# A change to a kernel

A Trainium2 kernel in Tile for eight cores. Each change is traced through the code before it is run; then its result is given, and at the end why.

## The inputs

From the reference program:

~~~python
kernel_name = 'mk_flamingo_gated_d1_seqx_r4_92b591'
~~~

The reference program's inputs, by name, type and shape, before any split over the cores:

~~~text
x: bfloat16 [8, 100, 1024]
ctx_4096: bfloat16 [8, 361, 1024]
g_xattn: bfloat16 [1]
g_ffn: bfloat16 [1]
L0_ffn_W_gate: bfloat16 [1024, 8]
L0_ffn_b_gate: bfloat16 [8]
L0_ffn_W_e: bfloat16 [8, 1024, 1024]
L0_ffn_b_e: bfloat16 [8, 1024]
~~~

## The kernel

This version passes the check below.

~~~python
from concourse import bass, mybir
from concourse.libnrt import get_dma_mask_from_physical, logical_to_physical_core_id, PhysicalAddress
from concourse.kernels.custom_comms.operand import DstId, remote_transfer
BF = mybir.dt.bfloat16
F32 = mybir.dt.float32
ALU = mybir.AluOpType
ACT = mybir.ActivationFunctionType
AX = mybir.AxisListType
ALL = ("core_a", "core_b", "hbm")
NT = 100
NK = 361
D = 1024
NE = 8
C = 64
KC = D // 128
KT = ((0, 128), (128, 128), (256, 105))
EPS = 1e-5
HH = D // 2
QS = ((0, 256), (256, 256))
EORD = (0, 2, 4, 6, 1, 3, 5, 7)
EARLY = 6
def input_shard_spec():
    return {
        "x": (ALL, None, None),
        "ctx_4096": (ALL, None, None),
        "L0_ffn_W_e": (None, None, "hbm"),
        "L0_ffn_b_e": (None, "hbm"),
    }
def _bits(mask, n, skip=0):
    e = [i for i in range(16) if mask >> i & 1][skip:skip + n]
    assert len(e) == n
    return sum(1 << i for i in e)
class Peers:
    def __init__(self, arm):
        self.rank = arm.logical % NE
        base = arm.logical - self.rank
        self.me = arm.pa
        self.pa = []
        for r in range(NE):
            ph = logical_to_physical_core_id(base + r, arm.pa.node_id, trn_type="TRN2")
            self.pa.append(PhysicalAddress.from_phys(ph))
        assert self.pa[self.rank].phys == arm.pa.phys, (self.pa[self.rank].phys, arm.pa.phys)
    def mask(self, r):
        return get_dma_mask_from_physical(self.me.phys, self.pa[r].phys)
    def id(self, r):
        return DstId(rid=self.pa[r].rid, pnc=self.pa[r].pnc)
def kernel(tc, ins, outs):
    nc = tc.nc
    x, ctx = ins["x"], ins["ctx_4096"]
    Wg, bg = ins["L0_ffn_W_gate"], ins["L0_ffn_b_gate"]
    We, be = ins["L0_ffn_W_e"], ins["L0_ffn_b_e"]
    gx, gf = ins["g_xattn"], ins["g_ffn"]
    out = outs[0]
    with (
        tc.sbuf_pool(name="sb", bufs=1) as sb,
        tc.psum_pool(name="ps", bufs=1) as ps,
    ):
        def T(shape, dt, name):
            return sb.tile(shape, dt, name=name)
        def pm(name="m"):
            return ps.tile([128, 512], F32, tag="m", bufs=5, name=name)
        def pt(shape, name="t", dt=BF):
            return ps.tile(shape, dt, tag="t", bufs=3, name=name)
        xn_m = T([NT, D], BF, "xn_m")
        pk_m = T([NT, 2, NE], BF, "pk_m")
        x1h = T([NT, 2, HH], F32, "x1h")
        og = [T([NT, 4, 2, 2, w], BF, f"og{q}") for q, (o, w) in enumerate(QS)]
        with tc.collective(
            replica_groups=[list(range(NE))],
            shared_outs=[xn_m[:], pk_m[:], x1h[:]] + [g[:] for g in og], sems=3 + 2 * len(QS),
        ) as cc:
            s_xn, s_pk, s_x1 = cc.sems[0:3]
            s_g = [cc.sems[3 + 2 * q:5 + 2 * q] for q in range(len(QS))]
            with tc.manual_schedule(engines={mybir.EngineType.PE, mybir.EngineType.Activation, mybir.EngineType.DVE, mybir.EngineType.SP}):
                x_sb = T([NT, D], BF, "x_sb")
                ctx_sb = T([128, 3, D + 18], BF, "ctx_sb")
                w_sb = T([128, NE, KC, HH], BF, "w_sb")
                wg_sb = T([128, KC, 9], BF, "wg_sb")
                b_sb = T([128, NE, HH], BF, "b_sb")
                be_sb = T([NE, HH], BF, "be_sb")
                sm = T([128, 16], BF, "sm")
                gate = T([1, 16], BF, "gate")
                ones = T([128, 512], BF, "ones")
                pk = T([NT, 2, NE], BF, "pk")
                wt = T([128, 1], F32, "wt")
                nc.vector.memset(wt[:], 0.0)
                nc.vector.memset(ones[:], 1.0)
                nc.vector.memset(wg_sb[:, :, 8:9], 1.0)
                nc.scalar.activation(wt[:], wt[:], ACT.Exp)
                nc.sync.dma_start(out=ctx_sb[:, 0, 0:D], in_=ctx[0, 0:128, :])
                nc.scalar.dma_start(out=x_sb[:], in_=x[0])
                for t, (o, n) in enumerate(KT):
                    if t:
                        nc.sync.dma_start(out=ctx_sb[:n, t, 0:D], in_=ctx[0, o:o + n, :])
                nc.sync.dma_start(out=wg_sb[:, :, 0:8], in_=Wg[:, :].rearrange("(p k) e -> p k e", k=KC))
                nc.sync.dma_start(out=sm[:, 0:1], in_=gx[:].unsqueeze(0).broadcast_to([128, 1]))
                nc.sync.dma_start(out=sm[:, 1:2], in_=gf[:].unsqueeze(0).broadcast_to([128, 1]))
                nc.sync.dma_start(out=sm[:, 8:16], in_=bg[:].unsqueeze(0).broadcast_to([128, NE]))
                def load_w(q, e):
                    o, w = QS[q]
                    nc.sync.dma_start(
                        out=w_sb[:, e, :, o:o + w], in_=We[e, :, o:o + w].rearrange("(p k) h -> p k h", k=KC)
                    )
                for e in EORD[:EARLY]:
                    load_w(0, e)
                def warm(n):
                    m = pm("warm")
                    for _ in range(n):
                        nc.tensor.matmul(m[:], ones[:, 0:128], ones[:], start=True, stop=True)
                ident = T([128, 128], BF, "ident")
                upper = T([128, 128], BF, "upper")
                iot = T([NT, NE, C], BF, "iot")
                nc.gpsimd.affine_select(ident[:], ones[:, 0:128], pattern=[[1, 128]], compare_op=ALU.is_equal, fill=0.0, base=0, channel_multiplier=-1)
                nc.gpsimd.affine_select(upper[:], ones[:, 0:128], pattern=[[1, 128]], compare_op=ALU.is_gt, fill=0.0, base=0, channel_multiplier=-1)
                mhalf = T([128, 1], F32, "mhalf")
                nc.gpsimd.memset(mhalf[:], -0.5)
                nc.gpsimd.iota(iot[:], pattern=[[0, NE], [1, C]], base=-128, channel_multiplier=0, allow_small_or_imprecise_dtypes=True)
                tieb = T([NT, NE], F32, "tieb")
                nc.gpsimd.iota(tieb[:], pattern=[[1, NE]], base=0, channel_multiplier=0, allow_small_or_imprecise_dtypes=True)
                ctxT = T([128, KC, 384], BF, "ctxT")
                nc.gpsimd.tensor_copy(ctxT[:, :, NK:NK + NE], wg_sb[:, :, 0:8])
                def rstd(var, name):
                    r = T([NT, 1], F32, name)
                    v = T([NT, 1], F32, name + "v")
                    nc.gpsimd.tensor_scalar(v[:], var, EPS, None, op0=ALU.add)
                    nc.gpsimd.tensor_tensor(r[:], v[:], mhalf[:NT], op=ALU.pow)
                    return r
                xT = T([128, KC, NT], BF, "xT")
                NS = NK + NE
                A, S = pm("A"), pm("S")
                def ctx_T(t):
                    o, n = KT[t]
                    cv = ctx_sb[:n, t, 0:D].rearrange("q (p k) -> q k p", k=KC)
                    tp = pt([128, KC, 128], "cTp")
                    for k in range(KC):
                        nc.tensor.transpose(tp[:, k, 0:n], cv[:, k], ident[:n, :n])
                    nc.scalar.copy(ctxT[:, 0:3, o:o + n], tp[:, 0:3, 0:n])
                    nc.vector.tensor_copy(ctxT[:, 3:8, o:o + n], tp[:, 3:8, 0:n])
                def row_sums(t):
                    o, n = KT[t]
                    for k in range(KC):
                        nc.tensor.matmul(S[:NT, o:o + n], ones[:, :NT], ctxT[:, k, o:o + n], start=(k == 0), stop=(k == KC - 1))
                warm(6)
                ctx_T(0)
                xv = x_sb[:].rearrange("q (p k) -> q k p", k=KC)
                tpx = pt([128, KC, NT], "xTp")
                for k in range(KC):
                    nc.tensor.transpose(tpx[:, k], xv[:, k], ident[:NT, :NT])
                nc.scalar.copy(xT[:, 0:3], tpx[:, 0:3])
                nc.vector.tensor_copy(xT[:, 3:8], tpx[:, 3:8])
                row_sums(0)
                ctx_T(1)
                for k in range(KC):
                    nc.tensor.matmul(S[:NT, 384:385], xT[:, k], ones[:, 0:1], start=(k == 0), stop=(k == KC - 1))
                nm = T([NT, 1], F32, "nm")
                nc.vector.tensor_scalar(nm[:], S[:NT, 384:385], -1.0 / D, None, op0=ALU.mult)
                ctx_T(2)
                row_sums(1)
                row_sums(2)
                nmS = T([NT, NK], F32, "nmS")
                nc.scalar.activation(nmS[:], S[:NT, 0:NK], ACT.Copy, scale=nm[:])
                st = T([NT, 2, 6], F32, "st")
                for h in range(2):
                    nc.vector.bn_stats(st[:, h], x_sb[:, 512 * h:512 * h + 512])
                mv = T([NT, 2], F32, "mv")
                nc.vector.bn_aggr(mv[:], st[:])
                rs = rstd(mv[:, 1:2], "rs")
                for k in range(KC):
                    nc.tensor.matmul(A[:NT, 0:NS], xT[:, k], ctxT[:, k, 0:NS], start=(k == 0), stop=(k == KC - 1))
                Ac = T([NT, NK], F32, "Ac")
                mx = T([NT, 1], F32, "mx")
                nc.vector.tensor_tensor_reduce(Ac[:], A[:NT, 0:NK], nmS[:], 1.0, -3.0e38, ALU.add, ALU.max, mx[:])
                nb = T([NT, 1], F32, "nb")
                nc.vector.scalar_tensor_tensor(nb[:], mx[:], -1.0, rs[:], op0=ALU.mult, op1=ALU.mult)
                P = T([NT, NK], BF, "P")
                Z = T([NT, 1], F32, "Z")
                nc.scalar.activation(P[:], Ac[:], ACT.Exp, bias=nb[:], scale=rs[:], accum_out=Z[:])
                G = pm("G")
                for k in range(KC):
                    nc.tensor.matmul(G[:NT, 40:48], ones[:, :NT], wg_sb[:, k, 0:8], start=(k == 0), stop=(k == KC - 1))
                for t, (o, n) in enumerate(KT):
                    for k in range(KC):
                        nc.tensor.matmul(G[:n, 12 * t:12 * t + 9], ctxT[:, k, o:o + n], wg_sb[:, k], start=(k == 0), stop=(k == KC - 1))
                warm(2)
                xw = T([NT, NE], F32, "xw")
                nc.vector.tensor_copy(xw[:], A[:NT, NK:NS])
                for t, (o, n) in enumerate(KT):
                    nc.vector.tensor_copy(ctx_sb[:n, t, D:D + 9], G[:n, 12 * t:12 * t + 9])
                    nc.vector.tensor_tensor(ctx_sb[:n, t, D + 9:D + 18], G[:n, 12 * t:12 * t + 9], ctx_sb[:n, t, D:D + 9], op=ALU.subtract)
                sw = T([NT, NE], F32, "sw")
                nc.vector.tensor_copy(sw[:], G[:NT, 40:48])
                th = T([128, 2], F32, "th")
                nc.scalar.activation(th[:], sm[:, 0:2], ACT.Tanh)
                t2h = T([128, 1], F32, "t2h")
                bb = T([NT, NE], F32, "bb")
                nc.vector.scalar_tensor_tensor(bb[:], tieb[:], -1e-6, sm[:NT, 8:16], op0=ALU.mult, op1=ALU.add)
                nc.vector.tensor_scalar(t2h[:], th[:, 1:2], 0.5, None, op0=ALU.mult)
                PT = T([128, 3, NT], BF, "PT")
                tp = pt([128, 3, NT], "PTp")
                for t, (o, n) in enumerate(KT):
                    nc.tensor.transpose(tp[:n, t], P[:, o:o + n], ident[:NT, :NT])
                nc.scalar.copy(PT[:, 0:1], tp[:, 0:1])
                nc.vector.tensor_copy(PT[:, 1:2], tp[:, 1:2])
                nc.vector.tensor_copy(PT[:KT[2][1], 2], tp[:KT[2][1], 2])
                tz = T([NT, 1], F32, "tz")
                nc.vector.reciprocal(tz[:], Z[:])
                nc.vector.tensor_tensor(tz[:], tz[:], th[:NT, 0:1], op=ALU.mult)
                tzd = T([NT, 1], F32, "tzd")
                nc.vector.tensor_scalar(tzd[:], tz[:], 1.0 / D, None, op0=ALU.mult)
                x1 = T([NT, D], F32, "x1")
                sq = T([NT, D], BF, "sq")
                cps = [pm("c0"), pm("c1")]
                L = pm("L")
                for t, (o, n) in enumerate(KT):
                    for v in range(2):
                        nc.tensor.matmul(L[:NT, 0:9], PT[:n, t], ctx_sb[:n, t, D + 9 * v:D + 9 * v + 9], start=(t == 0 and v == 0), stop=(t == 2 and v == 1))
                for h in range(4):
                    for t, (o, n) in enumerate(KT):
                        nc.tensor.matmul(cps[h // 2][:NT, 256 * (h % 2):256 * (h % 2) + 256], PT[:n, t], ctx_sb[:n, t, 256 * h:256 * h + 256], start=(t == 0), stop=(t == 2))
                warm(8)
                nm2 = T([NT, 1], F32, "nm2")
                m2 = T([NT, 1], F32, "m2")
                nm32 = T([NT, 1], F32, "nm32")
                nc.vector.scalar_tensor_tensor(m2[:], L[:NT, 8:9], tzd[:], nm[:], op0=ALU.mult, op1=ALU.subtract)
                nc.vector.tensor_scalar(nm32[:], m2[:], -1.0 / 32, None, op0=ALU.mult)
                vs = T([NT, 4], F32, "vs")
                for h in range(4):
                    hs = slice(256 * h, 256 * h + 256)
                    nc.vector.scalar_tensor_tensor(x1[:, hs], cps[h // 2][:NT, 256 * (h % 2):256 * (h % 2) + 256], tz[:], x_sb[:, hs], op0=ALU.mult, op1=ALU.add)
                    nc.scalar.activation(sq[:, hs], x1[:, hs], ACT.Square, bias=nm32[:], scale=1.0 / 32, accum_out=vs[:, h:h + 1])
                u = T([NT, NE], F32, "u")
                nc.vector.scalar_tensor_tensor(u[:], L[:NT, 0:8], tz[:], xw[:], op0=ALU.mult, op1=ALU.add)
                nc.vector.tensor_scalar(nm2[:], m2[:], -1.0, None, op0=ALU.mult)
                u2 = T([NT, NE], F32, "u2")
                nc.vector.scalar_tensor_tensor(u2[:], sw[:], nm2[:], u[:], op0=ALU.mult, op1=ALU.add)
                var2 = T([NT, 1], F32, "var2")
                nc.vector.tensor_reduce(var2[:], vs[:], axis=AX.X, op=ALU.add)
                rs2 = rstd(var2[:], "rs2")
                nmr = T([NT, 1], F32, "nmr")
                nc.vector.tensor_tensor(nmr[:], nm2[:], rs2[:], op=ALU.mult)
                xn = T([NT, D], BF, "xn")
                nc.scalar.activation(xn[:, 0:384], x1[:, 0:384], ACT.Identity, bias=nmr[:], scale=rs2[:])
                nc.scalar.activation(xn[:, 384:768], x1[:, 384:768], ACT.Identity, bias=nmr[:], scale=rs2[:])
                lg = T([NT, NE], F32, "lg")
                nc.vector.scalar_tensor_tensor(lg[:], u2[:], rs2[:], bb[:], op0=ALU.mult, op1=ALU.add)
                t8 = T([NT, NE], F32, "t8")
                nc.vector.max(t8[:], lg[:])
                msk = pk[:, 1]
                nc.vector.tensor_scalar(msk, lg[:], t8[:, 1:2], None, op0=ALU.is_ge)
                nc.tensor.matmul(L[:NT, 16:24], upper[:NT, :NT], msk, start=True, stop=True)
                nc.vector.tensor_scalar(xn[:, 768:1024], x1[:, 768:1024], rs2[:], nmr[:], op0=ALU.mult, op1=ALU.add)
                pos = T([NT, NE], BF, "pos")
                nc.vector.scalar_tensor_tensor(pos[:], msk, -128.0, L[:NT, 16:24], op0=ALU.mult, op1=ALU.add)
                sel = [T([NT, NE, C], BF, "sel_o"), T([NT, NE, C], BF, "sel_m")]
                def make_sel(b, src, r):
                    v = lambda a: a.rearrange("q (j r) c -> q r j c", r=2)[:, r]
                    pr = src.rearrange("q (j r) -> q r j", r=2)[:, r]
                    nc.vector.tensor_tensor(v(sel[b][:]), v(iot[:]), pr.unsqueeze(2).broadcast_to([NT, 4, C]), op=ALU.is_equal)
                make_sel(0, pos[:], 0)
                pv = pk[:, 0].rearrange("q (j r) -> q j r", r=2)
                pov = pos[:].rearrange("q (j r) -> q j r", r=2)
                for r in range(2):
                    nc.vector.tensor_copy(pv[:, :, 1 - r], pov[:, :, r])
                make_sel(0, pos[:], 1)
                nc.sync.dma_start(out=gate[:], in_=pk[0:1, :, :].rearrange("q a e -> q (a e)"))
                nc.sync.dma_start(out=b_sb[:], in_=be[:, :].unsqueeze(0).broadcast_to([128, NE, HH]))
                nc.sync.dma_start(out=be_sb[:], in_=be[:, :])
                for e in EORD[EARLY:]:
                    load_w(0, e)
                for q in range(1, len(QS)):
                    for e in EORD:
                        load_w(q, e)
                for arm in tc.SwitchCoreId([mybir.EngineType.Pool], n=512):
                    p = Peers(arm)
                    mate, hb = p.rank ^ 1, p.rank % 2
                    lo8, hi8 = _bits(p.mask(mate), 8), _bits(p.mask(mate), 8, 8)
                    def snd(sem, trs):
                        cc.remote_dma_fused([
                            remote_transfer(dst_ids=[p.id(r)], dma_engine_mask=m, remote_sem=sem.sem, src=s, dst=d)
                            for r, m, s, d in trs
                        ])
                    snd(s_xn, [(mate, lo8 | hi8, xn[:], xn_m[:])])
                    snd(s_pk, [(mate, lo8 | hi8, pk[:], pk_m[:])])
                    snd(s_x1, [
                        (p.rank, lo8, x1[:, HH * hb:HH * hb + HH], x1h[:, 0]),
                        (mate, hi8, x1[:, HH * (1 - hb):HH * (1 - hb) + HH], x1h[:, 1]),
                    ])
                xs = T([128, NE, KC, 128], BF, "xs")
                selT = T([128, 2, 4, NT], BF, "selT")
                mT = T([NE, 2, NT], BF, "mT")
                def compact(b, g, kp):
                    src = (xn, xn_m)[b]
                    v = src[:].rearrange("q (p k) -> q k p", k=KC)
                    si = g if b == 0 else 1 - g
                    off = 64 * si
                    sv = sel[b][:].rearrange("q (j r) c -> q r j c", r=2)[:, si]
                    xv_ = xs[:].rearrange("p (j r) k c -> p r k j c", r=2)[:, g]
                    m = pm("xsp")
                    for kk in range(2):
                        nc.tensor.matmul(m[:, 256 * kk:256 * kk + 256], v[:, 2 * kp + kk], sv, start=True, stop=True)
                    d = xv_[:, 2 * kp:2 * kp + 2, :, off:off + 64]
                    s = m[:].rearrange("p (k j c) -> p k j c", k=2, j=4)
                    if kp % 2:
                        nc.vector.tensor_copy(d, s)
                    else:
                        nc.scalar.copy(d, s)
                def sel_T(b):
                    tp = pt([128, 5, NT], "selTp")
                    sv = sel[b][:].rearrange("q (j r) c -> q j (r c)", r=2)
                    for j in range(4):
                        nc.tensor.transpose(tp[:, j], sv[:, j], ident[:NT, :NT])
                    nc.tensor.transpose(tp[:NE, 4], msk if b == 0 else pk_m[:, 1], ident[:NT, :NT])
                    nc.scalar.copy(selT[:, b], tp[:, 0:4])
                    nc.scalar.copy(mT[:, b], tp[:NE, 4])
                z = T([128, 2, 4, HH], BF, "z")
                osb = [T([NT, 2, w], BF, f"osb{q}") for q, (o, w) in enumerate(QS)]
                def ffn(q, e):
                    o, w = QS[q]
                    m = pm("y")
                    for k in range(KC):
                        nc.tensor.matmul(m[:, 0:w], xs[:, e, k], w_sb[:, e, k, o:o + w], start=(k == 0), stop=(k == KC - 1))
                    for i in range(2):
                        b = i if e % 2 == 0 else 1 - i
                        r = slice(64 * i, 64 * i + 64)
                        nc.vector.scalar_tensor_tensor(
                            z[r, b, e // 2, o:o + w], b_sb[r, e, o:o + w], -1.0, m[r, 0:w], op0=ALU.mult, op1=ALU.max
                        )
                def combine(q):
                    o, w = QS[q]
                    for b in range(2):
                        m = pm("o")
                        nc.tensor.matmul(m[:NT, 0:w], mT[:, b], be_sb[:, o:o + w], start=True, stop=False)
                        for j in range(4):
                            nc.tensor.matmul(m[:NT, 0:w], selT[:, b, j], z[:, b, j, o:o + w], start=False, stop=(j == 3))
                        nc.vector.scalar_tensor_tensor(
                            osb[q][:, b], m[:NT, 0:w], t2h[:NT], x1h[:, b, o:o + w], op0=ALU.mult, op1=ALU.add
                        )
                for g in range(2):
                    for kp in range(4):
                        compact(0, g, kp)
                sel_T(0)
                cc.wait_inc(s_pk, 16, acquire=[pk_m[:]])
                cc.wait_inc(s_xn, 16, acquire=[xn_m[:]])
                for r in (1, 0):
                    make_sel(1, pk_m[:, 0], r)
                for kp in range(4):
                    compact(1, 0, kp)
                cc.wait_inc(s_x1, 16, acquire=[x1h[:]])
                ffn(0, EORD[0])
                compact(1, 1, 0)
                compact(1, 1, 1)
                ffn(0, EORD[1])
                compact(1, 1, 2)
                compact(1, 1, 3)
                ffn(0, EORD[2])
                sel_T(1)
                for e in EORD[3:]:
                    ffn(0, e)
                combine(0)
                for q in range(1, len(QS)):
                    for e in EORD:
                        ffn(q, e)
                    combine(q)
            for arm in tc.SwitchCoreId([mybir.EngineType.Pool, mybir.EngineType.SP], n=512):
                p = Peers(arm)
                hb, s4 = p.rank % 2, p.rank // 2
                m0 = p.mask(0)
                nb_ = bin(m0).count("1") // 2
                for q in range(len(QS)):
                    cc.remote_dma_fused([
                        remote_transfer(dst_ids=[p.id(0)], dma_engine_mask=_bits(m0, nb_, nb_ * b),
                                        remote_sem=s_g[q][p.rank // 4].sem, src=osb[q][:, b],
                                        dst=og[q][:, s4, b ^ hb, hb])
                        for b in range(2)
                    ])
                if p.rank == 0:
                    for q, (o, w) in enumerate(QS):
                        for dd, inc in ((0, 4 * 16), (1, 4 * 8)):
                            cc.wait_inc(s_g[q][dd], inc, acquire=[og[q][:, 2 * dd:2 * dd + 2]])
                            for hb_ in range(2):
                                nc.sync.dma_start(
                                    out=out[4 * dd:4 * dd + 4, :, HH * hb_ + o:HH * hb_ + o + w].rearrange("b q h -> q b h"),
                                    in_=og[q][:, 2 * dd:2 * dd + 2, :, hb_].rearrange("q s b h -> q (s b) h"),
                                )
~~~

## The check

Each version is built for the chip and then run in the instruction-level simulator with its race detector on. The run must end, and the outputs must be finite and agree with the reference within bounds. A version can fail by a data race, a semaphore race, a deadlock, NaN or inf, wrong values, a read of memory that it has not written, or a refusal by the build. The simulator fills memory that was never written with NaN and refuses most reads of bytes that still belong to an earlier tile. Tile gives a tile its slot at its first write; tiles of one tag take their slots in the order in which the code first writes them, while other ready work may be reordered; a deadlock over slots is found when the kernel is built.

## Change 1, to the kernel above

~~~diff
--- before.py
+++ after.py
@@ -18,7 +18,7 @@
 HH = D // 2
 QS = ((0, 256), (256, 256))
 EORD = (0, 2, 4, 6, 1, 3, 5, 7)
-EARLY = 6
+EARLY = 8
 def input_shard_spec():
     return {
         "x": (ALL, None, None),
@@ -64,13 +64,14 @@
         xn_m = T([NT, D], BF, "xn_m")
         pk_m = T([NT, 2, NE], BF, "pk_m")
         x1h = T([NT, 2, HH], F32, "x1h")
-        og = [T([NT, 4, 2, 2, w], BF, f"og{q}") for q, (o, w) in enumerate(QS)]
+        og = [[T([NT, 4, 2, w], BF, f"og{q}{b}") for b in range(2)] for q, (o, w) in enumerate(QS)]
         with tc.collective(
             replica_groups=[list(range(NE))],
-            shared_outs=[xn_m[:], pk_m[:], x1h[:]] + [g[:] for g in og], sems=3 + 2 * len(QS),
+            shared_outs=[xn_m[:], pk_m[:], x1h[:]] + [g[:] for gs in og for g in gs], sems=8,
         ) as cc:
             s_xn, s_pk, s_x1 = cc.sems[0:3]
-            s_g = [cc.sems[3 + 2 * q:5 + 2 * q] for q in range(len(QS))]
+            s_g0 = cc.sems[3]
+            s_g = [cc.sems[4:6], cc.sems[6:8]]
             with tc.manual_schedule(engines={mybir.EngineType.PE, mybir.EngineType.Activation, mybir.EngineType.DVE, mybir.EngineType.SP}):
                 x_sb = T([NT, D], BF, "x_sb")
                 ctx_sb = T([128, 3, D + 18], BF, "ctx_sb")
@@ -121,9 +122,7 @@
                 nc.gpsimd.tensor_copy(ctxT[:, :, NK:NK + NE], wg_sb[:, :, 0:8])
                 def rstd(var, name):
                     r = T([NT, 1], F32, name)
-                    v = T([NT, 1], F32, name + "v")
-                    nc.gpsimd.tensor_scalar(v[:], var, EPS, None, op0=ALU.add)
-                    nc.gpsimd.tensor_tensor(r[:], v[:], mhalf[:NT], op=ALU.pow)
+                    nc.gpsimd.tensor_scalar(r[:], var, EPS, -0.5, op0=ALU.add, op1=ALU.pow)
                     return r
                 xT = T([128, KC, NT], BF, "xT")
                 NS = NK + NE
@@ -140,7 +139,7 @@
                     o, n = KT[t]
                     for k in range(KC):
                         nc.tensor.matmul(S[:NT, o:o + n], ones[:, :NT], ctxT[:, k, o:o + n], start=(k == 0), stop=(k == KC - 1))
-                warm(6)
+                warm(4)
                 ctx_T(0)
                 xv = x_sb[:].rearrange("q (p k) -> q k p", k=KC)
                 tpx = pt([128, KC, NT], "xTp")
@@ -148,15 +147,14 @@
                     nc.tensor.transpose(tpx[:, k], xv[:, k], ident[:NT, :NT])
                 nc.scalar.copy(xT[:, 0:3], tpx[:, 0:3])
                 nc.vector.tensor_copy(xT[:, 3:8], tpx[:, 3:8])
-                row_sums(0)
                 ctx_T(1)
                 for k in range(KC):
                     nc.tensor.matmul(S[:NT, 384:385], xT[:, k], ones[:, 0:1], start=(k == 0), stop=(k == KC - 1))
+                ctx_T(2)
                 nm = T([NT, 1], F32, "nm")
                 nc.vector.tensor_scalar(nm[:], S[:NT, 384:385], -1.0 / D, None, op0=ALU.mult)
-                ctx_T(2)
-                row_sums(1)
-                row_sums(2)
+                for t in range(3):
+                    row_sums(t)
                 nmS = T([NT, NK], F32, "nmS")
                 nc.scalar.activation(nmS[:], S[:NT, 0:NK], ACT.Copy, scale=nm[:])
                 st = T([NT, 2, 6], F32, "st")
@@ -165,6 +163,12 @@
                 mv = T([NT, 2], F32, "mv")
                 nc.vector.bn_aggr(mv[:], st[:])
                 rs = rstd(mv[:, 1:2], "rs")
+                th = T([128, 2], F32, "th")
+                nc.scalar.activation(th[:], sm[:, 0:2], ACT.Tanh)
+                t2h = T([128, 1], F32, "t2h")
+                bb = T([NT, NE], F32, "bb")
+                nc.vector.scalar_tensor_tensor(bb[:], tieb[:], -1e-6, sm[:NT, 8:16], op0=ALU.mult, op1=ALU.add)
+                nc.vector.tensor_scalar(t2h[:], th[:, 1:2], 0.5, None, op0=ALU.mult)
                 for k in range(KC):
                     nc.tensor.matmul(A[:NT, 0:NS], xT[:, k], ctxT[:, k, 0:NS], start=(k == 0), stop=(k == KC - 1))
                 Ac = T([NT, NK], F32, "Ac")
@@ -183,24 +187,18 @@
                         nc.tensor.matmul(G[:n, 12 * t:12 * t + 9], ctxT[:, k, o:o + n], wg_sb[:, k], start=(k == 0), stop=(k == KC - 1))
                 warm(2)
                 xw = T([NT, NE], F32, "xw")
+                sw = T([NT, NE], F32, "sw")
                 nc.vector.tensor_copy(xw[:], A[:NT, NK:NS])
+                nc.vector.tensor_copy(sw[:], G[:NT, 40:48])
                 for t, (o, n) in enumerate(KT):
                     nc.vector.tensor_copy(ctx_sb[:n, t, D:D + 9], G[:n, 12 * t:12 * t + 9])
+                for t, (o, n) in enumerate(KT):
                     nc.vector.tensor_tensor(ctx_sb[:n, t, D + 9:D + 18], G[:n, 12 * t:12 * t + 9], ctx_sb[:n, t, D:D + 9], op=ALU.subtract)
-                sw = T([NT, NE], F32, "sw")
-                nc.vector.tensor_copy(sw[:], G[:NT, 40:48])
-                th = T([128, 2], F32, "th")
-                nc.scalar.activation(th[:], sm[:, 0:2], ACT.Tanh)
-                t2h = T([128, 1], F32, "t2h")
-                bb = T([NT, NE], F32, "bb")
-                nc.vector.scalar_tensor_tensor(bb[:], tieb[:], -1e-6, sm[:NT, 8:16], op0=ALU.mult, op1=ALU.add)
-                nc.vector.tensor_scalar(t2h[:], th[:, 1:2], 0.5, None, op0=ALU.mult)
                 PT = T([128, 3, NT], BF, "PT")
                 tp = pt([128, 3, NT], "PTp")
                 for t, (o, n) in enumerate(KT):
                     nc.tensor.transpose(tp[:n, t], P[:, o:o + n], ident[:NT, :NT])
-                nc.scalar.copy(PT[:, 0:1], tp[:, 0:1])
-                nc.vector.tensor_copy(PT[:, 1:2], tp[:, 1:2])
+                nc.scalar.copy(PT[:, 0:2], tp[:, 0:2])
                 nc.vector.tensor_copy(PT[:KT[2][1], 2], tp[:KT[2][1], 2])
                 tz = T([NT, 1], F32, "tz")
                 nc.vector.reciprocal(tz[:], Z[:])
@@ -209,25 +207,32 @@
                 nc.vector.tensor_scalar(tzd[:], tz[:], 1.0 / D, None, op0=ALU.mult)
                 x1 = T([NT, D], F32, "x1")
                 sq = T([NT, D], BF, "sq")
-                cps = [pm("c0"), pm("c1")]
+                CH = ((0, 256), (256, 384), (640, 384))
+                cps = []
                 L = pm("L")
+                def attend(o, w):
+                    m = pm("c")
+                    for t, (ko, n) in enumerate(KT):
+                        nc.tensor.matmul(m[:NT, 0:w], PT[:n, t], ctx_sb[:n, t, o:o + w], start=(t == 0), stop=(t == 2))
+                    cps.append(m)
+                attend(*CH[0])
                 for t, (o, n) in enumerate(KT):
                     for v in range(2):
                         nc.tensor.matmul(L[:NT, 0:9], PT[:n, t], ctx_sb[:n, t, D + 9 * v:D + 9 * v + 9], start=(t == 0 and v == 0), stop=(t == 2 and v == 1))
-                for h in range(4):
-                    for t, (o, n) in enumerate(KT):
-                        nc.tensor.matmul(cps[h // 2][:NT, 256 * (h % 2):256 * (h % 2) + 256], PT[:n, t], ctx_sb[:n, t, 256 * h:256 * h + 256], start=(t == 0), stop=(t == 2))
-                warm(8)
+                attend(*CH[1])
+                attend(*CH[2])
+                warm(7)
                 nm2 = T([NT, 1], F32, "nm2")
                 m2 = T([NT, 1], F32, "m2")
                 nm32 = T([NT, 1], F32, "nm32")
-                nc.vector.scalar_tensor_tensor(m2[:], L[:NT, 8:9], tzd[:], nm[:], op0=ALU.mult, op1=ALU.subtract)
-                nc.vector.tensor_scalar(nm32[:], m2[:], -1.0 / 32, None, op0=ALU.mult)
-                vs = T([NT, 4], F32, "vs")
-                for h in range(4):
-                    hs = slice(256 * h, 256 * h + 256)
-                    nc.vector.scalar_tensor_tensor(x1[:, hs], cps[h // 2][:NT, 256 * (h % 2):256 * (h % 2) + 256], tz[:], x_sb[:, hs], op0=ALU.mult, op1=ALU.add)
-                    nc.scalar.activation(sq[:, hs], x1[:, hs], ACT.Square, bias=nm32[:], scale=1.0 / 32, accum_out=vs[:, h:h + 1])
+                vs = T([NT, 3], F32, "vs")
+                for i, (o, w) in enumerate(CH):
+                    hs = slice(o, o + w)
+                    nc.vector.scalar_tensor_tensor(x1[:, hs], cps[i][:NT, 0:w], tz[:], x_sb[:, hs], op0=ALU.mult, op1=ALU.add)
+                    if i == 0:
+                        nc.vector.scalar_tensor_tensor(m2[:], L[:NT, 8:9], tzd[:], nm[:], op0=ALU.mult, op1=ALU.subtract)
+                        nc.vector.tensor_scalar(nm32[:], m2[:], -1.0 / 32, None, op0=ALU.mult)
+                    nc.scalar.activation(sq[:, hs], x1[:, hs], ACT.Square, bias=nm32[:], scale=1.0 / 32, accum_out=vs[:, i:i + 1])
                 u = T([NT, NE], F32, "u")
                 nc.vector.scalar_tensor_tensor(u[:], L[:NT, 0:8], tz[:], xw[:], op0=ALU.mult, op1=ALU.add)
                 nc.vector.tensor_scalar(nm2[:], m2[:], -1.0, None, op0=ALU.mult)
@@ -300,7 +305,7 @@
                         nc.tensor.matmul(m[:, 256 * kk:256 * kk + 256], v[:, 2 * kp + kk], sv, start=True, stop=True)
                     d = xv_[:, 2 * kp:2 * kp + 2, :, off:off + 64]
                     s = m[:].rearrange("p (k j c) -> p k j c", k=2, j=4)
-                    if kp % 2:
+                    if (g + kp) % 3 == 1:
                         nc.vector.tensor_copy(d, s)
                     else:
                         nc.scalar.copy(d, s)
@@ -313,7 +318,7 @@
                     nc.scalar.copy(selT[:, b], tp[:, 0:4])
                     nc.scalar.copy(mT[:, b], tp[:NE, 4])
                 z = T([128, 2, 4, HH], BF, "z")
-                osb = [T([NT, 2, w], BF, f"osb{q}") for q, (o, w) in enumerate(QS)]
+                osb = [[T([NT, w], BF, f"osb{q}{b}") for b in range(2)] for q, (o, w) in enumerate(QS)]
                 def ffn(q, e):
                     o, w = QS[q]
                     m = pm("y")
@@ -327,58 +332,68 @@
                         )
                 def combine(q):
                     o, w = QS[q]
+                    ms = [pm("o"), pm("o")]
                     for b in range(2):
-                        m = pm("o")
-                        nc.tensor.matmul(m[:NT, 0:w], mT[:, b], be_sb[:, o:o + w], start=True, stop=False)
-                        for j in range(4):
-                            nc.tensor.matmul(m[:NT, 0:w], selT[:, b, j], z[:, b, j, o:o + w], start=False, stop=(j == 3))
+                        nc.tensor.matmul(ms[b][:NT, 0:w], mT[:, b], be_sb[:, o:o + w], start=True, stop=False)
+                        for j in range(3):
+                            nc.tensor.matmul(ms[b][:NT, 0:w], selT[:, b, j], z[:, b, j, o:o + w], start=False, stop=False)
+                    for b in range(2):
+                        nc.tensor.matmul(ms[b][:NT, 0:w], selT[:, b, 3], z[:, b, 3, o:o + w], start=False, stop=True)
                         nc.vector.scalar_tensor_tensor(
-                            osb[q][:, b], m[:NT, 0:w], t2h[:NT], x1h[:, b, o:o + w], op0=ALU.mult, op1=ALU.add
+                            osb[q][b][:], ms[b][:NT, 0:w], t2h[:NT], x1h[:, b, o:o + w], op0=ALU.mult, op1=ALU.add
                         )
-                for g in range(2):
-                    for kp in range(4):
-                        compact(0, g, kp)
-                sel_T(0)
+                for kp in range(4):
+                    compact(0, 0, kp)
+                compact(0, 1, 0)
                 cc.wait_inc(s_pk, 16, acquire=[pk_m[:]])
                 cc.wait_inc(s_xn, 16, acquire=[xn_m[:]])
                 for r in (1, 0):
                     make_sel(1, pk_m[:, 0], r)
                 for kp in range(4):
                     compact(1, 0, kp)
-                cc.wait_inc(s_x1, 16, acquire=[x1h[:]])
+                compact(0, 1, 1)
+                compact(0, 1, 2)
                 ffn(0, EORD[0])
+                compact(0, 1, 3)
                 compact(1, 1, 0)
+                ffn(0, EORD[1])
                 compact(1, 1, 1)
-                ffn(0, EORD[1])
                 compact(1, 1, 2)
                 compact(1, 1, 3)
                 ffn(0, EORD[2])
+                sel_T(0)
+                ffn(0, EORD[3])
                 sel_T(1)
-                for e in EORD[3:]:
+                cc.wait_inc(s_x1, 16, acquire=[x1h[:]])
+                for e in EORD[4:]:
                     ffn(0, e)
+                ffn(1, EORD[0])
                 combine(0)
-                for q in range(1, len(QS)):
-                    for e in EORD:
-                        ffn(q, e)
-                    combine(q)
+                for e in EORD[1:]:
+                    ffn(1, e)
+                combine(1)
+            def og_ap(o, w, b, s0, n):
+                base = out[0:1, 0:1, 0:1]
+                NB = NT * D
+                off, st = (0, NB + HH) if b == 0 else (HH, NB - HH)
+                return bass.AP(out.tensor, out.offset + 2 * s0 * NB + off + o, [[D, NT], [2 * NB, n], [st, 2], [1, w]])
             for arm in tc.SwitchCoreId([mybir.EngineType.Pool, mybir.EngineType.SP], n=512):
                 p = Peers(arm)
-                hb, s4 = p.rank % 2, p.rank // 2
+                hb, s4, far = p.rank % 2, p.rank // 2, p.rank // 4
                 m0 = p.mask(0)
-                nb_ = bin(m0).count("1") // 2
-                for q in range(len(QS)):
-                    cc.remote_dma_fused([
-                        remote_transfer(dst_ids=[p.id(0)], dma_engine_mask=_bits(m0, nb_, nb_ * b),
-                                        remote_sem=s_g[q][p.rank // 4].sem, src=osb[q][:, b],
-                                        dst=og[q][:, s4, b ^ hb, hb])
-                        for b in range(2)
-                    ])
+                for q in range(2):
+                    for b in range(2):
+                        cc.remote_dma_fused([
+                            remote_transfer(dst_ids=[p.id(0)], dma_engine_mask=m0,
+                                            remote_sem=(s_g[b][far] if q else s_g0).sem, src=osb[q][b][:],
+                                            dst=og[q][b][:, s4, b ^ hb])
+                        ])
                 if p.rank == 0:
-                    for q, (o, w) in enumerate(QS):
-                        for dd, inc in ((0, 4 * 16), (1, 4 * 8)):
-                            cc.wait_inc(s_g[q][dd], inc, acquire=[og[q][:, 2 * dd:2 * dd + 2]])
-                            for hb_ in range(2):
-                                nc.sync.dma_start(
-                                    out=out[4 * dd:4 * dd + 4, :, HH * hb_ + o:HH * hb_ + o + w].rearrange("b q h -> q b h"),
-                                    in_=og[q][:, 2 * dd:2 * dd + 2, :, hb_].rearrange("q s b h -> q (s b) h"),
-                                )
+                    o, w = QS[0]
+                    cc.wait_inc(s_g0, 2 * (4 * 16 + 4 * 8), acquire=[g[:] for g in og[0]])
+                    for b in range(2):
+                        nc.sync.dma_start(out=og_ap(o, w, b, 0, 4), in_=og[0][b][:])
+                    o, w = QS[1]
+                    for b, dd in ((0, 0), (1, 0), (0, 1), (1, 1)):
+                        cc.wait_inc(s_g[b][dd], 4 * (8 if dd else 16), acquire=[og[1][b][:, 2 * dd:2 * dd + 2]])
+                        nc.sync.dma_start(out=og_ap(o, w, b, 2 * dd, 2), in_=og[1][b][:, 2 * dd:2 * dd + 2])
~~~

### Trace

1. The diff, in order.
- `EARLY = 8`: all eight q=0 weight loads are issued early.
- `og` becomes four tiles `[NT,4,2,w]`; `sems=8`, with `s_g0 = cc.sems[3]` and `s_g` pairs at 4:6 and 6:8.
- `rstd` becomes one `gpsimd.tensor_scalar` with add then pow.
- `warm(4)`; all `row_sums` move after `ctx_T(2)`.
- `th`, `t2h`, `bb` move up; the `sw` copy moves up; the G copies split into two loops; `PT[:, 0:2]` becomes one scalar copy.
- Attention chunks become `CH`, one "m" tile each; `L` is written after chunk 0; `vs` has 3 columns; `warm(7)`.
- `compact` picks its copy engine by `(g + kp) % 3 == 1`; `osb` becomes four tiles; `combine` interleaves two banks.
- The compact/ffn/sel_T/wait order changes.
- The tail sends one transfer per (q,b), waits on new totals, and stores through a hand-built `og_ap`.

2. Weights. `EORD[:8]` covers all experts and `EORD[8:]` is empty, so each q=0 slice is loaded exactly once. q=1 loads are unchanged. `b_sb` and `be_sb` still load before any `ffn` or `combine` traces a read.

3. `rstd`: is each operand written? `var` is `mv[:,1:2]` or `var2`, both fp32 SBUF and complete. The result is (var+1e-5)^-0.5, as before. GpSimd touches no PSUM here. `mhalf` is merely left unread. The ALU pow was already executed on this engine; the immediate form brings no new memory.

4. Bank S. The first group is now `S[:NT, 384:385]`, then `nm` reads it, then `row_sums(0..2)` write 0:128, 128:256, 256:361. Does a later `start` destroy an earlier sum? The Trainium skill's PSUM page says `first_mm` clears bits, not data, and each group runs k=0..7 to its end before the next starts. Column 384 is complete by then. `nm` (DVE) and the next matmul share the bank; `nm` is traced first, so the bank dependency makes PE wait. `nmS` reads 0:361, all written.

5. Tag "t", three slots: cTp0, xTp, cTp1, then cTp2 takes cTp0's slot after its two copies. Those copies depend on cTp0's transposes and on nothing of cTp2. PTp and two selTp follow likewise. No cycle.

6. Moved scalars. `th` needs `sm`, whose DMAs are issued before the weight loads; `bb` needs `tieb` and `sm`. Both are written before their reads. `tz` reads `th` later. `sw` and `xw` read finished G and A columns. Each G subtraction reads a `ctx_sb` column group copied in the preceding loop. `PT[:, 0:2]` reads tp for t=0 and 1, both n=128, so no unwritten rows; t=2 is still restricted to 105 rows.

7. Tag "m", five slots, in first-write order: warm, S, A, G, warm, then c0, L, c1, c2, warm. Could c1 wait on something behind it? A's last readers are `Ac` and `xw`, neither needing c1. S's last reader `nmS` feeds `Ac`, hence P and PT, so it ends before L starts. G is read into `ctx_sb`, which L's matmuls need anyway. L is created before c0 but gets its slot at its first write, after c0. This order is free of cycles.

8. Chunks: 0+256, 256+384=640, 640+384=1024, the whole row; 384 fp32 is 1536 bytes, inside one bank. At i=0, `m2` and `nm32` are computed before the Square that uses `nm32`; i=1 and i=2 reuse it. `vs` columns 0..2 are all written and `var2` sums exactly three. `u` reads L[0:8] before the `upper` matmul writes 16:24.

9. Compaction order. Are the xs columns complete before each `ffn`? Even experts need g=0: `compact(0,0,0..3)` fills off 0, and `compact(1,0,0..3)` with si=1 fills off 64; all eight precede `ffn(0,0)`. Odd experts start at `EORD[4]`: `compact(0,1,0)`, then 1, 2, then 3 after the first ffn; `compact(1,1,0)` before the second ffn, 1..3 before the third. All are done. `make_sel(1)` for both r precedes `compact(1,0,0)`, after the pk_m and xn_m acquires. The new copy selector still writes every d once.

10. `combine(0)` comes after `ffn(1,0)`. Its z columns 0:256 come from all eight q=0 calls; `ffn(1,0)` writes 256:512. `sel_T(0)`, `sel_T(1)` and the x1h acquire precede it. ms[0] and ms[1] are separate banks, so each `start` clears only its own; each gets bias, j=0..2, then j=3 with stop. Two o tiles plus preceding y tiles retire in queue order within five slots. Each y is released by its z writes, which do not need the o tiles.

11. Could the moved waits hang across cores? The sends need only xn, pk, x1, all produced before any wait, so no core's send rests on its mate's later work.

12. Tail counts. The old code split m0 into halves; 4·16 near and 4·8 far implied 16 and 8 engines for both halves together. Now each transfer uses all of m0: 16 or 8. `s_g0` gets 2·(4·16+4·8)=192, exactly the wait, so no subset of increments reaches it. This heeds the DMA page's caution about transfers sharing a semaphore, since only the full total is awaited. For q=1, `s_g[b][far]` gets 64 or 32; the wait uses 16 or 8 times 4 and matches. Indices 0..7 fit `sems=8` without overlap.

13. Tail placement. Old destination: batch j=b^hb, half hb. New tile b, index j, so half = j^b. b=0: j=0 is batch 0 half 0, offset 0; j=1 is batch 1 half 1, step NB+HH. b=1: j=0 has hb=1, offset HH; j=1 is batch 1 half 0, at NB = HH+(NB-HH). Both match `og_ap`. Rank 7, b=1: s4=3, j=0, batch 6 half 1: offset 6·NB+HH, correct. Last element at s0=2, n=2, b=0, o=256: 6·NB+NB+HH+99·D+511 = 8·NB-1, in bounds. Shapes `[NT,4,2,w]` and `[NT,2,2,w]` agree with the sources, and dim 0 alone steps partitions on the SBUF side.

14. Can the stores overlap? b=0 and b=1 hit complementary halves, q separates 256-column ranges, dd separates batches. Is `out.tensor` valid? `out` is indexed and rearranged like an access pattern, which carries tensor and offset; the unused `base` does nothing. Space is unchanged apart from small tiles.

15. No fault was found. The riskiest new access is the hand-built store of `og[0][b]` after one shared semaphore; the 192 total and the `(HH, NB - HH)` offsets close it. The residual risk is builder acceptance of the `tensor_scalar` pow and the raw pattern. A pass is forecast.

Verdict before the run: it passes the check (chance of passing: 83 in 100).

### Result

The version was refused by the build.

~~~text
AssertionError: tensor_scalar on nc.gpsimd: op0=add and op1=pow must each be one of bypass, add, subtract, mult, max, min, is_equal, is_gt, is_ge, is_le, is_lt, the Pool engine's TENSOR_SCALAR op set (neuron-cc: NCC_IXCG966 "Instruction engine check failed (Pool)"; a bit-vector op pair is a Vector-engine-only form there, NCC_IBIR766). not_equal and the bit-vector ops run on nc.vector.tensor_scalar; divide, pow, mod and abs_max on neither engine's tensor_scalar
~~~

## Trying a fix

The message refuses `tensor_scalar` on `nc.gpsimd` with op0=add and op1=pow: add is in the Pool engine's listed set, pow is on neither engine's. The line is `nc.gpsimd.tensor_scalar(r[:], var, EPS, -0.5, op0=ALU.add, op1=ALU.pow)` in `rstd`, which the change fused; `rs` meets it first, `rs2` would follow. Moving it to `nc.vector` would be refused too, so the repair restores the add and the `tensor_tensor` pow with `mhalf`. No other printed `tensor_scalar` uses pow. A draft with only that repair, discarded by the tool, was refused with "'bass_rust.DRamTensorHandle' object has no attribute 'tensor'". In `og_ap`, `out` is that handle, yet the change reads `out.tensor`. Indexing a handle gives an access pattern, which carries tensor and offset, so the unused `base` supplies both.

~~~diff
--- before.py
+++ after.py
@@ -123,5 +123,7 @@
                 def rstd(var, name):
                     r = T([NT, 1], F32, name)
-                    nc.gpsimd.tensor_scalar(r[:], var, EPS, -0.5, op0=ALU.add, op1=ALU.pow)
+                    v = T([NT, 1], F32, name + "v")
+                    nc.gpsimd.tensor_scalar(v[:], var, EPS, None, op0=ALU.add)
+                    nc.gpsimd.tensor_tensor(r[:], v[:], mhalf[:NT], op=ALU.pow)
                     return r
                 xT = T([128, KC, NT], BF, "xT")
@@ -377,5 +379,5 @@
                 NB = NT * D
                 off, st = (0, NB + HH) if b == 0 else (HH, NB - HH)
-                return bass.AP(out.tensor, out.offset + 2 * s0 * NB + off + o, [[D, NT], [2 * NB, n], [st, 2], [1, w]])
+                return bass.AP(base.tensor, base.offset + 2 * s0 * NB + off + o, [[D, NT], [2 * NB, n], [st, 2], [1, w]])
             for arm in tc.SwitchCoreId([mybir.EngineType.Pool, mybir.EngineType.SP], n=512):
                 p = Peers(arm)
~~~

The passing kernel already built both `rstd` instructions, and the two `v` tiles cost 4 bytes per partition each. `base` starts at element 0, so its offset leaves the arithmetic of `og_ap` unchanged: the last element is 8·NB-1. The draft reached `og_ap`, so the code traced before it was accepted. Still unseen are the constructor's acceptance of the raw pattern, the slot order of tag "m", and the race check on the 192 of `s_g0`. Chance of passing: 81 in 100.

The patched version was refused by the build.

~~~text
ValueError: Unable to balance aps with more than 3 dims for APs out and og00_103 with shapes [100, 4, 2, 256] and [100, 8, 1, 256]; aps [[1024, 100], [204800, 4], [102912, 2], [1, 256]] and [[2048, 100], [256, 8], [1, 1], [1, 256]]
Generated at kernel.py:397
ant_traceback:   File "test.py", line 546, in test_kernel
_ret = kernel(tc, ins, outs)
File "kernel.py", line 397, in kernel
nc.sync.dma_start(out=og_ap(o, w, b, 0, 4), in_=og[0][b][:])
I-2272:  SP DMACopy wait:S[DMAHW3_88]>=48 wait:S[DMAHOSTGEN0_88]>=16 wait:S[collective_3_88]>=192 out=[sym_ap(out)] in=[sym_ap(og00_103)] queue=qSPDynamicHW mode=Copy oob_is_err=True cce_op=AluOpType.bypass single_packet=False ant_dge_precooked=False  update:S[DMAHW3_88]+=16 layer=timed_kernel
~~~

### A second try, on top of the first

Both faults of the first try are gone, and its patch let a third show that they hid. The message cannot balance access patterns of more than 3 dims. The destination `[[1024, 100], [204800, 4], [102912, 2], [1, 256]]` is `og_ap` for b=0: row D, two batches 2·NB, NB+HH, and w. Two steps of 102912 make 205824, not 204800, so the middle dims cannot merge. The source's do, into `[256, 8]`, since 2·256 is the step of its s dimension. The change's `og_ap` walks both j in one store; b=1 (NB-HH = 101888) and the q=1 stores have the same slip. A repair needs at most three dims on each side. One store per j leaves `[[D, NT], [2 * NB, n], [1, w]]`, starting j·st further on, and keeps the per-tile sends and waits.

~~~diff
--- before.py
+++ after.py
@@ -375,9 +375,9 @@
                     ffn(1, e)
                 combine(1)
-            def og_ap(o, w, b, s0, n):
+            def og_ap(o, w, b, j, s0, n):
                 base = out[0:1, 0:1, 0:1]
                 NB = NT * D
                 off, st = (0, NB + HH) if b == 0 else (HH, NB - HH)
-                return bass.AP(base.tensor, base.offset + 2 * s0 * NB + off + o, [[D, NT], [2 * NB, n], [st, 2], [1, w]])
+                return bass.AP(base.tensor, base.offset + 2 * s0 * NB + off + j * st + o, [[D, NT], [2 * NB, n], [1, w]])
             for arm in tc.SwitchCoreId([mybir.EngineType.Pool, mybir.EngineType.SP], n=512):
                 p = Peers(arm)
@@ -395,7 +395,9 @@
                     cc.wait_inc(s_g0, 2 * (4 * 16 + 4 * 8), acquire=[g[:] for g in og[0]])
                     for b in range(2):
-                        nc.sync.dma_start(out=og_ap(o, w, b, 0, 4), in_=og[0][b][:])
+                        for j in range(2):
+                            nc.sync.dma_start(out=og_ap(o, w, b, j, 0, 4), in_=og[0][b][:, :, j])
                     o, w = QS[1]
                     for b, dd in ((0, 0), (1, 0), (0, 1), (1, 1)):
                         cc.wait_inc(s_g[b][dd], 4 * (8 if dd else 16), acquire=[og[1][b][:, 2 * dd:2 * dd + 2]])
-                        nc.sync.dma_start(out=og_ap(o, w, b, 2 * dd, 2), in_=og[1][b][:, 2 * dd:2 * dd + 2])
+                        for j in range(2):
+                            nc.sync.dma_start(out=og_ap(o, w, b, j, 2 * dd, 2), in_=og[1][b][:, 2 * dd:2 * dd + 2, j])
~~~

Each store now has shape [100, n, 256] on both sides, three dims, with the source's s step 512 and the destination's 204800. The starts are 0 and NB+HH for b=0, HH and NB for b=1, so every batch and half is written once. The tail issues 12 stores instead of 6, all behind the same acquires. The message printed the 192 wait, so the build had ordered the kernel; the race check and the values are still unseen. Chance of passing: 86 in 100.

The patched version passed the check.

The run confirms that the build takes the patched version and that values and race check pass; it was not run on a chip. The patch cures all three faults for the check and adds no order. It gives up the fused `rstd` and the single store over both j, so 12 stores replace 6; the per-tile sends, the waits and the new compute order stay. Each `v` tile holds 4 bytes per partition, but its slot is padded to 32, so the first try understated that cost. No printed line needs a like repair.

## Why change 1 failed

Three build rules decide, all read from the messages. A Pool `tensor_scalar` takes only ops of its own set. A tensor handle, unlike a slice of it, has no `tensor` attribute. A DMA's two sides must fit in three dims after merging.

The passing kernel met them with a `tensor_tensor` pow against `mhalf`, with slices of `out` and no hand-built pattern, and with one `hb_` half per store, where s and b merge into one step.

On a chip. The build refuses this version, so no program exists and nothing reaches a chip.

The trace in hindsight. Step 3 went wrong: "The ALU pow was already executed on this engine; the immediate form brings no new memory." It carried legality from `tensor_tensor` to a different instruction. The sign was printed: the passing `rstd` spent two instructions and a constant tile of -0.5 on what one immediate would otherwise do.

Step 14 asked whether `out.tensor` is valid and answered from the fact that `out` can be indexed. Indexing yields the pattern; it does not make `out` one. The unused `base` was the sign.

Step 13 matched the shapes and offsets, which do agree, but did not count dims. The old store looped over `hb_` and so had three.

Step 15 named the `tensor_scalar` pow and the raw pattern as residual risk, yet forecast a pass at 83. The 192 total and the offsets that it leaned on hold, but decide nothing here.

To carry over. When a change fuses two Pool instructions into one `tensor_scalar`, check each op against that instruction's own op set. When it fuses two stores into one hand-built pattern, check that the object used has the attributes read from it, and count the dims of each side that cannot merge: equal shapes and right offsets do not make the DMA buildable.
